# A change to a kernel

A Trainium2 kernel in raw Bass. Each change is traced through the code before it is run; then its result is given, and at the end why.

## The inputs

From the reference program:

~~~python
kernel_name = 'mk_perceiver_d2_seqx_r2_9aad09'
~~~

The reference program's inputs, by name, type and shape:

~~~text
x: float32 [16, 64, 512]
ctx_512: float32 [16, 1601, 256]
L0_xattn_Wq: float32 [512, 512]
L0_xattn_bq: float32 [512]
L0_xattn_Wk: float32 [256, 512]
L0_xattn_bk: float32 [512]
L0_xattn_Wv: float32 [256, 512]
L0_xattn_bv: float32 [512]
L0_xattn_Wo: float32 [512, 512]
L0_xattn_bo: float32 [512]
L0_attn_W_logA: float32 [16, 1, 32]
L0_attn_b_logA: float32 [16, 1]
L0_attn_W_XBC: float32 [16, 160, 32]
L0_attn_b_XBC: float32 [16, 160]
L0_attn_W_gate: float32 [16, 32, 32]
L0_attn_b_gate: float32 [16, 32]
L0_attn_W_out: float32 [512, 512]
L0_attn_b_out: float32 [512]
L0_ffn_router_w: float32 [16, 512]
L0_ffn_router_b: float32 [16]
L0_ffn_w1: float32 [2048, 512]
L0_ffn_b1: float32 [2048]
L0_ffn_w2: float32 [512, 2048]
L0_ffn_b2: float32 [512]
L1_xattn_Wq: float32 [512, 512]
L1_xattn_bq: float32 [512]
L1_xattn_Wk: float32 [256, 512]
L1_xattn_bk: float32 [512]
L1_xattn_Wv: float32 [256, 512]
L1_xattn_bv: float32 [512]
L1_attn_Wq: float32 [512, 64]
L1_attn_Wk: float32 [512, 64]
L1_attn_Wv: float32 [512, 512]
L1_ffn_w_gate: float32 [1536, 512]
L1_ffn_w_up: float32 [1536, 512]
L1_ffn_w_down: float32 [512, 1536]
~~~

## The kernel

This version passes the check below. Parts that the changes do not touch are left out, as marked.

~~~python
from contextlib import ExitStack
import numpy as np
import concourse.bass as bass
from concourse import mybir
F32 = mybir.dt.float32
BF16 = mybir.dt.bfloat16
I16 = mybir.dt.int16
U16 = mybir.dt.uint16
ALU = mybir.AluOpType
ACT = mybir.ActivationFunctionType
AX = mybir.AxisListType.X
P = 128
B, L, D = 16, 64, 512
TOK = B * L
NT = TOK // P
# ... lines 16 to 18 left out
H, DH = 16, D // 16
# ... lines 20 to 24 left out
QW = 401
QUARTERS = [(0, QW)] + [(QW + (QW - 1) * c, QW - 1) for c in range(3)]
NKP = 4 * QW
PTILES = [(n, min(P, NKP - n)) for n in range(0, NKP, P)]
# ... lines 29 to 38 left out
QMAX = 32767.0
class Kit:
    def __init__(self, nc, d, out):
# ... lines 42 to 45 left out
        self.picks = nc.dram_tensor("head_picks", (P, H * P), BF16, kind="Internal").ap()
        self.w1 = nc.dram_tensor("ffn_w1_parts", (4, P, 2, KD, 512), BF16, kind="Internal").ap()
        self.w2 = nc.dram_tensor("ffn_w2_parts", (P, 2, NB, D), BF16, kind="Internal").ap()
        self.queries = nc.dram_tensor("q_rows", (B, P // 4, 4 * 2 * KD * L), BF16, kind="Internal").ap()
        self.scratch = {n: nc.dram_tensor(f"parts_{n}", (P, 2, WCOLS), BF16, kind="Internal").ap()
                        for n in Dequant.MATRICES}
    def sb(self, ctx, name, shape, dt=F32):
        return ctx.enter_context(self.nc.sbuf_tensor(name, shape, dt))
    def ps(self, ctx, name, shape, dt=F32):
        return ctx.enter_context(self.nc.psum_tensor(name, shape, dt))
    def sem(self, ctx, name):
        self.used.append(self.nc.alloc_semaphore(name=name))
        return self.used[-1]
# ... lines 59 to 73 left out
class Norm:
    def __init__(self, k, ctx, name, x, ident, banks, xT, loaded=None, xhat=None, split=None, home=None):
        self.split = split
        self.x, self.ident, self.banks, self.xT = x, ident, banks, xT
# ... lines 78 to 99 left out
    def small_on_vector(self, dve):
        before = NT if self.loaded else 0
# ... lines 102 to 112 left out
        dve.reciprocal(r, root).then_inc(self.s_var, 1)
        dve.wait_ge(self.s_var, 2)
        dve.tensor_tensor(u, r, r, ALU.mult).then_inc(self.s_var, 1)
        dve.wait_ge(self.s_var, 3)
        dve.tensor_tensor(u, u, ve, ALU.mult).then_inc(self.s_var, 1)
        dve.wait_ge(self.s_var, 4)
        dve.tensor_scalar(u, u, -0.5, 1.5, ALU.mult, ALU.add).then_inc(self.s_var, 1)
        dve.wait_ge(self.s_var, 5)
        dve.tensor_tensor(self.rstd[:, :, 0], r, u, ALU.mult).then_inc(self.s_var, 1)
        dve.wait_ge(self.s_var, 6)
    def hat_on_vector(self, dve, tiles):
        for t in tiles:
            dve.tensor_scalar(self.xhat[:, t, :], self.x[:, t, :], self.meanvar[:, t, 0:1],
                              self.rstd[:, t, :], ALU.subtract, ALU.mult).then_inc(self.s_hat, 1)
# ... lines 127 to 156 left out
class SharedNorm(Norm):
# ... lines 158 to 190 left out
    def on_vector(self, dve):
        self.small_on_vector(dve)
        dve.scalar_tensor_tensor(self.shift[:], self.meanvar[:, :, 0], -1.0, self.rstd[:, :, 0], ALU.mult,
                                 ALU.mult).then_inc(self.s_shift, 1)
# ... lines 195 to 200 left out
for _kind, _n in (("K", 0), ("K", 1), ("V", 0), ("K", 2), ("V", 1), ("K", 3), ("V", 2), ("V", 3)):
    if _kind == "K":
        PROJ += [("K", _n, m) for m in range(KD)]
    else:
        PROJ += [("V", (min(P * t + P, NKP) - 1) // QW, t) for t in ((0, 1, 2), (3, 4, 5), (6, 7, 8), (9, 10, 11, 12))[_n]]
# ... lines 206 to 211 left out
NPT = len(PTILES)
NKT = NPT * P
# ... lines 214 to 216 left out
def batch_plan(b):
    slots = []
    for p in range(NPAIR if b < B else 4):
        steps = [("proj", n) for n in range(*SLICES[p])] if b < B - 1 else []
        if b == B - 1:
            steps.append(("tile", p - 1) if p else ("bias", 0))
        if 2 <= NPAIR * b + p < NPAIR * B + 2:
# ... lines 224 to 226 left out
        if b == B and p == 3:
# ... lines 228 to 230 left out
PLANS = [batch_plan(b) for b in range(B + 1)]
# ... lines 232 to 234 left out
def ring_events(b, p):
    g = RING_BASE[b] + sum(1 for s in PLANS[b][:p] for e in s if e[0] != "pv")
    groups = 0
    for e in PLANS[b][p]:
        if e[0] == "pv":
            yield e, None, False
        else:
            yield e, g, groups == EXP_AFTER and b < B
# ... lines 243 to 246 left out
def cross0_batches(k, ident, tri, low, qT, wk, wv, bk, catT, bvT, wo):
    nc, d = k.nc, k.d
    with ExitStack() as ctx:
        stage = k.sb(ctx, "x0_stage", [P, 2, KC, QW])
        chi = k.sb(ctx, "x0_ctx_hi", [P, KC, NKP], BF16)
        clo = k.sb(ctx, "x0_ctx_lo", [P, KC, NKP], BF16)
        qp = k.sb(ctx, "x0_q_rows", [P, 2, 4, 2, KD, L], BF16)
        kT = k.sb(ctx, "x0_kT", [P, 2, 2, KD, NKP], BF16)
        v = k.sb(ctx, "x0_v", [P, 2, NPT, H, 2, DH], BF16)
        prob = k.sb(ctx, "x0_prob", [P, 2, NKP])
# ... lines 257 to 263 left out
        ph_of = [a[:, 0:2 * NKT].bitcast(BF16).rearrange("p (u h n) -> p u h n", u=2, h=2) for a in homes]
        sums_of = [a[:, 2 * NKT:2 * NKT + NPAIR * L].rearrange("p (a q) -> p a q", a=NPAIR) for a in homes]
        shares_of = [a[:, 2 * NKT + NPAIR * L:2 * NKT + NPAIR * L + 4 * L] for a in homes]
# ... lines 267 to 270 left out
        home_x = k.x
# ... lines 272 to 284 left out
        picks = pT[:].rearrange("p u h t n -> p (u h t n)")[:, 0:H * P].rearrange("p (h n) -> p h n", h=H)
# ... lines 286 to 296 left out
        s_pick = k.sem(ctx, "q0_picks_set")
        s_kept = k.sem(ctx, "q0_picks_kept")
# ... lines 299 to 306 left out
        spilled = k.sem(ctx, "x0_q_spilled")
# ... lines 308 to 310 left out
        set_ph = k.sem(ctx, "x0_prob_pad_set")
# ... lines 312 to 314 left out
        hi_done = k.sem(ctx, "x0_hi_done")
        ring_free = k.sem(ctx, "x0_ring_free")
        s_done = k.sem(ctx, "x0_scores_done")
        max_done = k.sem(ctx, "x0_max_done")
        exp_done = k.sem(ctx, "x0_exp_done")
        ph_done = k.sem(ctx, "x0_prob_high_done")
        pl_done = k.sem(ctx, "x0_prob_low_done")
        pl_last = k.sem(ctx, "x0_last_prob_low_done")
        th_in = [k.sem(ctx, f"x0_turned_high_in{n}") for n in range(2)]
        tl_in = [k.sem(ctx, f"x0_turned_low_in{n}") for n in range(2)]
        pv_done = k.sem(ctx, "x0_pv_done")
        inv_done = k.sem(ctx, "x0_inv_done")
        sum_done = k.sem(ctx, "x0_sum_done")
# ... lines 328 to 334 stand in the diff
        PAIRS = NPAIR * B
        LAST = PAIRS - NPAIR
# ... lines 337 to 343 stand in the diff
                if b >= B:
                    return
                if ready is not None:
                    sp.wait_ge(clo_done, ready)
                n0, n = QUARTERS[c]
                sp.dma_start(stage[:, c % 2, :, 0:n], ctxT[:, b, :, n0:n0 + n]).then_inc(ctx_in[c % 2], 16)
            def load_queries(b, free):
                if b >= B:
                    return
                if free is not None:
                    sp.wait_ge(s_done, free)
                for r in range(4):
                    sp.dma_start(qp[32 * r:32 * r + 32, b % 2].rearrange("p a h m q -> p (a h m q)"),
                                 k.queries[b]).then_inc(qp_in[b % 2], 16)
            xv = d["x"].rearrange("(t p) n -> p t n", p=P)
            for n in range(2):
                sp.dma_start(x[:, 4 * n:4 * n + 4, :], xv[:, 4 * n:4 * n + 4, :]).then_inc(s_x[n], 16)
            sp.dma_start(wkf, d["L0_xattn_Wk"].rearrange("(j p) n -> p j n", p=P)).then_inc(s_wkv, 16)
            sp.dma_start(wvf, d["L0_xattn_Wv"].rearrange("(j p) n -> p j n", p=P)).then_inc(s_wkv, 16)
            sp.dma_start(bk[:], d["L0_xattn_bk"]).then_inc(s_wkv, 16)
            sp.dma_start(wq, d["L0_xattn_Wq"].rearrange("(j p) n -> p j n", p=P)).then_inc(s_w, 16)
            sp.dma_start(bq, d["L0_xattn_bq"]).then_inc(s_w, 16)
            load_chunk(0, 0, None)
            load_chunk(0, 1, None)
# ... lines 368 to 376 stand in the diff
                             qT[32 * a:32 * a + 32].rearrange("p b h m q -> p b (h m q)")).then_inc(spilled, 16)
            sp.wait_ge(spilled, 64)
            load_queries(0, None)
            load_queries(1, None)
            load_chunk(1, 0, 3)
            load_chunk(1, 1, 4)
# ... lines 383 to 388 stand in the diff
                    u = g % 2
                    sp.wait_ge(ph_done, g + 1)
                    if g >= 2:
                        sp.wait_ge(pv_done, g - 1)
                    ph = ph_of[g >= LAST]
                    sp.dma_start(pT[:, u, 0], ph[:, u, 0], transpose=True).then_inc(th_in[u], 16)
                    if g < PAIRS - 1:
                        sp.wait_ge(pl_done, g + 1)
                    else:
                        sp.wait_ge(pl_last, 1)
                    sp.dma_start(pT[:, u, 1], ph[:, u, 1], transpose=True).then_inc(tl_in[u], 16)
                    if g == LAST - 3:
                        sp.wait_ge(clo_done, 4 * B)
                        sp.dma_start(bo, d["L0_xattn_bo"].partition_broadcast(P)).then_inc(bo_in, 16)
                    if g == LAST + 2:
                        sp.wait_ge(ring_free, OUT + 1)
                        for n in range(2):
# ... lines 406 to 412 stand in the diff
                        load_queries(b + 1, NPAIR * b)
                    if p == 3:
                        load_chunk(b + 2, 1, 4 * b + 8)
                    if p == 6:
                        load_chunk(b + 2, 2, 4 * b + 9)
                    if p == 7:
# ... lines 419 to 425 stand in the diff
            pool.memset(ident[:], 0.0).then_inc(s_const, 1)
            pool.wait_ge(s_const, 1)
            pool.affine_select(out=ident[:], in_=ident[:], compare_op=ALU.not_equal, fill=1.0, base=0,
                               pattern=[[-1, P]], channel_multiplier=1).then_inc(s_ident, 1)
            for c in range(1, 4):
                pad = slice(QW * c + QW - 1, QW * c + QW)
                pool.memset(chi[:, :, pad], 0.0).then_inc(set_done, 1)
                pool.memset(clo[:, :, pad], 0.0).then_inc(set_done, 1)
            pool.memset(zero[:], 0.0).then_inc(set_done, 1)
            pool.wait_ge(set_done, 7)
            def high_part(b, c, ready):
                n = QUARTERS[c][1]
                pool.wait_ge(ctx_in[c % 2], 16 * (2 * b + (c // 2 + 1)))
                pool.wait_ge(ring_full, ready)
                pool.tensor_tensor(chi[:, :, QW * c:QW * c + n], stage[:, c % 2, :, 0:n],
                                   zero[:].unsqueeze(2).broadcast_to([P, KC, n]), ALU.add).then_inc(chi_done, 1)
            def low_part(b, c):
                n = QUARTERS[c][1]
                at = slice(QW * c, QW * c + n)
                pool.wait_ge(chi_done, 4 * b + c + 1)
                pool.tensor_tensor(clo[:, :, at], stage[:, c % 2, :, 0:n], chi[:, :, at],
# ... lines 447 to 452 stand in the diff
                pool.affine_select(out=picks, in_=picks, compare_op=ALU.not_equal, fill=1.0, base=-32 * n,
                                   pattern=[[-1, H], [0, P]], channel_multiplier=1).then_inc(s_pick, 1)
            pool.memset(tri[:], 1.0).then_inc(s_const, 1)
            pool.memset(low[:], 0.0).then_inc(s_const, 1)
            pool.wait_ge(s_const, 3)
            pool.affine_select(out=tri[:], in_=tri[:], compare_op=ALU.is_ge, fill=0.0, base=0,
                               pattern=[[1, P]], channel_multiplier=-1).then_inc(s_const, 1)
            pool.wait_ge(s_const, 4)
            pool.affine_select(out=tri[:, L:P], in_=tri[:, L:P], compare_op=ALU.is_ge, fill=0.0, base=-L,
                               pattern=[[0, P - L]], channel_multiplier=1).then_inc(s_const, 1)
            pool.affine_select(out=low[:], in_=low[:], compare_op=ALU.is_ge, fill=FAR, base=0,
                               pattern=[[-1, P]], channel_multiplier=1).then_inc(s_const, 1)
# ... lines 465 to 474 stand in the diff
            splits = {0: [("high", 1, 2)], 1: [("low", 1, 2)], 2: [("high", 1, 3)], 3: [("low", 1, 3)],
                      5: [("high", 2, 0)], 6: [("low", 2, 0)], 7: [("high", 2, 1), ("low", 2, 1)]}
            for b in range(B):
                for p in range(NPAIR):
                    g = NPAIR * b + p
                    for part, ahead, c in splits.get(p, ()):
                        if b + ahead < B:
                            if part == "high":
                                high_part(b + ahead, c, ring_number(b + ahead - 1, LAST_USE[c]) + 1)
                            else:
                                low_part(b + ahead, c)
                    if g == PAIRS - 1:
# ... lines 487 to 490 left out
                    ph = ph_of[g >= LAST]
                    pool.tensor_tensor(ph[:, g % 2, 1, 0:NKP], prob[:, g % 2, :], ph[:, g % 2, 0, 0:NKP],
                                       ALU.subtract).then_inc(pl_done, 1)
        @block.tensor
        def _(pe):
# ... lines 496 to 548 left out
            def bias_row(g):
# ... lines 550 to 552 left out
                for i in range(4):
                    last_i = pe.matmul(ring[g % RING][:], bvT[:, i:i + 1].broadcast_to([P, P]), wo[:, i, :],
# ... lines 555 to 563 left out
            def folded(b, g):
# ... lines 565 to 569 left out
                for r in range(2):
                    pe.matmul(ring[g % RING][L * r:L * r + L, 0:4 * L], fold[:].rearrange("p h d -> p (h d)"),
                              sums_of[b == B - 1][:, r::2, :], start=True, stop=True)
                for n in range(4):
                    for r in range(2):
                        for h in range(2):
                            pair = (NPAIR * b + 2 * n + r) % NINV
                            rows = slice(L * r + DH * h, L * r + DH * h + DH)
                            last = pe.matmul(ring[g % RING][rows, 4 * L + L * n:4 * L + L * n + L],
                                             rinv[:, pair:pair + 1].broadcast_to([P, DH]), ident[:, L * h:L * h + L],
# ... lines 580 to 597 left out
            for b, plan in enumerate(PLANS):
                for p in range(len(plan)):
                    if b < B:
                        scores_of(b, p)
                    for e, g, _ in ring_events(b, p):
# ... lines 603 to 609 left out
                        elif e[0] == "out":
                            if e[1] == B - 1:
                                k.keep_busy(pe, ident, score[:, 0:512], 8)
                            folded(e[1], g)
                            if e[1] == B - 1:
# ... lines 615 to 620 left out
        def _(act):
# ... lines 622 to 639 left out
            def high(g):
# ... lines 641 to 643 left out
                elif g == 0:
                    act.wait_ge(set_ph, 4)
                nc.scalar.copy(ph_of[g >= LAST][:, g % 2, 0, 0:NKP], prob[:, g % 2, :]).then_inc(ph_done, 1)
# ... lines 647 to 650 left out
            for b, plan in enumerate(PLANS):
                for p in range(len(plan)):
                    pair = NPAIR * b + p
                    todo = [exps, high] if b < B else []
                    seen = 0
                    for e, g, vector in ring_events(b, p):
# ... lines 657 to 662 left out
                        if e[0] == "out" and b == B - 1:
# ... lines 664 to 666 left out
                        if e[0] == "out":
                            act.wait_ge(hi_done, g)
                            act.wait_ge(ring_full, g + 1)
                            nc.scalar.copy(shares_of[e[1] == B - 1], ring[g % RING][:, 4 * L:8 * L]).then_inc(hi_done, 1)
# ... lines 671 to 678 left out
        def _(dve):
# ... lines 680 to 696 left out
                dve.wait_ge(hi_done, g + 1)
                if kind == "K":
                    n0, w = QW * c, QUARTERS[c][1]
                    dve.scalar_tensor_tensor(
                        kT[:, par, 1, m, n0:n0 + w], ring[g % RING][:, 0:w],
                        bk[:, KD * turned(c) + m:KD * turned(c) + m + 1],
                        kT[:, par, 0, m, n0:n0 + w], ALU.add, ALU.subtract).then_inc(ring_free, 1)
                else:
                    kw = PTILES[m][1]
                    dve.tensor_tensor(v[0:kw, par, m, :, 1, :],
                                      ring[g % RING][0:kw, :].rearrange("p (h d) -> p h d", h=H),
                                      v[0:kw, par, m, :, 0, :], ALU.subtract).then_inc(ring_free, 1)
            def inverse(g):
# ... lines 710 to 716 stand in the diff
                                  ALU.add).then_inc(x_done, 1)
                if t < NT - 1:
                    k.tile_stats(dve, home_x, t, (x_done, t + 1))
                else:
                    dve.wait_ge(x_done, NT)
            def summed(g):
                dve.wait_ge(pv_done, g + 1)
                dve.tensor_reduce(sums_of[g >= LAST][:, g % NPAIR, :], pv[:, 0:2 * L].rearrange("p (s q) -> p q s", s=2), AX,
                                  ALU.add).then_inc(sum_done, 1)
            def low_of_last():
                u = (PAIRS - 1) % 2
                dve.wait_ge(ph_done, PAIRS)
                dve.wait_ge(tl_in[u], 16 * (PAIRS // 2 - 1))
                ph = ph_of[1]
                dve.tensor_tensor(ph[:, u, 1, 0:NKP], prob[:, u, :], ph[:, u, 0, 0:NKP],
                                  ALU.subtract).then_inc(pl_last, 1)
            half = ident[:].rearrange("p (h s d) -> p h s d", h=2, s=2)
            norm.on_vector(dve)
            dve.wait_ge(s_ident, 1)
            dve.tensor_tensor(fold[:], half[:, :, 0, :], half[:, :, 1, :], ALU.add).then_inc(fold_set, 1)
# ... lines 737 to 744 left out
            for n, (m, c) in enumerate(qgroups):
                dve.wait_ge(s_q, n + 1)
                dve.tensor_scalar(qf[:, n % 2, :], quarter[2 + n % 2], bq[:, m:m + 1], float(DH) ** -0.5,
                                  ALU.add, ALU.mult).then_inc(s_qf, 1)
# ... lines 749 to 756 left out
            for c in range(1, 4):
                dve.memset(score[:, 512 * c + QW - 1:512 * c + QW], FAR).then_inc(set_pad, 1)
            dve.wait_ge(set_pad, 3)
            for n in range(NPROJ):
                project_lo(n, 0, n)
            for b, plan in enumerate(PLANS):
                for p in range(len(plan)):
                    pair = NPAIR * b + p
                    if b < B:
                        dve.wait_ge(s_done, pair + 1)
                        dve.tensor_reduce(nmax[:, pair % 2:pair % 2 + 1], scores, mybir.AxisListType.XY, ALU.max,
                                          negate=True).then_inc(max_done, 1)
                    if 3 <= pair < PAIRS + 3:
# ... lines 770 to 777 stand in the diff
                            if vector:
                                project_hi(e[1], 1 - b % 2, g)
                            project_lo(e[1], 1 - b % 2, g)
                        elif e[0] == "out":
                            dve.wait_ge(hi_done, g + 1)
                            dve.tensor_tensor(catT[:, :, L * e[1]:L * e[1] + L],
                                              ring[g % RING][:, 0:4 * L].rearrange("p (n q) -> p n q", n=4),
                                              shares_of[e[1] == B - 1].rearrange("p (n q) -> p n q", n=4), ALU.mult).then_inc(ring_free, 1)
                        elif e[0] in ("tile", "bias"):
                            t = e[1]
                            if e[0] == "bias":
                                dve.wait_ge(bo_in, 16)
                            elif t == 0:
                                dve.wait_ge(ring_free, BIAS + 1)
                            dve.wait_ge(ring_full, g + 1)
                            to, to_add = (kept[t], bo) if t < NT - 1 else (home_x[:, t, :], home_x[:, t, :])
                            if e[0] == "bias":
                                to, to_add = bo, bo
                            for n, done in ((0, hi_done), (D // 2, ring_free)):
                                w = slice(n, n + D // 2)
                                dve.tensor_tensor(to[:, w], ring[g % RING][:, w], to_add[:, w], ALU.add).then_inc(done, 1)
# ... lines 799 to 806 stand in the diff
NS = 64
XA = P + 4
SETS = (6, 0, 2)
def state_space(k, ident, tri, x):
    nc, d = k.nc, k.d
    with ExitStack() as ctx:
        xT = k.sb(ctx, "m_xT", [P, KD, TOK])
        wB = k.sb(ctx, "m_wB", [P, KD, NS])
        wC = k.sb(ctx, "m_wC", [P, KD, NS])
        wXA = k.sb(ctx, "m_wXA", [P, KD, XA])
        wG = k.sb(ctx, "m_wG", [P, KD, P])
        wO = k.sb(ctx, "m_wO", [P, KD, D])
        bB = k.sb(ctx, "m_bB", [P, 2, NPAIR])
# ... lines 820 to 843 left out
        banks = [two[n // 2][:, 512 * (n % 2):512 * (n % 2) + 512] for n in range(8)]
# ... lines 845 to 886 left out
        def _(pool):
# ... lines 888 to 891 left out
            for i in range(16):
# ... lines 893 to 896 left out
                pool.tensor_tensor(fw_parts[:, u, 0], fw[:, u], zero[:].broadcast_to([P, 1024]), ALU.add).then_inc(s_fhi, 1)
# ... lines 898 to 900 left out
        def _(sp):
# ... lines 902 to 911 left out
            sp.dma_start(sel3[:].rearrange("p h n -> p (h n)"), k.picks).then_inc(s_sel3, 16)
# ... lines 913 to 942 left out
        def _(pe):
# ... lines 944 to 965 left out
            for n, (w, g, c) in enumerate(steps):
# ... lines 967 to 971 left out
                for a in range(4):
                    r, half = slice(32 * a, 32 * a + 32), NS * ((a + c) % 2)
                    last = pe.matmul(banks[SETS[n % 3] + a // 2][half:half + NS, :], (wB, wC)[w][r, g, :],
# ... lines 975 to 1003 left out
            for n, (t, g) in enumerate(units):
# ... lines 1005 to 1016 left out
                for a in range(4):
                    half = NS * ((a + t // 4) % 2)
                    r = slice(half, half + NS)
# ... lines 1020 to 1058 left out
        def _(dve):
# ... lines 1060 to 1074 left out
            dve.tensor_scalar(barred[:], tri[:].unsqueeze(1).broadcast_to([P, 4, P]), -BARRED, BARRED,
                              ALU.mult, ALU.add).then_inc(s_bar, 1)
            dve.wait_ge(s_c, 1)
            for n in range(2):
# ... lines 1079 to 1089 left out
                dve.tensor_scalar(minus3[part_rows, c], cum3[part_rows, c], -1.0, None, ALU.mult).then_inc(s_cumT, 1)
# ... lines 1091 to 1095 left out
            def gated(n):
                t, g = units[n]
                dve.wait_ge(s_y, n + 1)
                dve.tensor_tensor(yg[:, g, t * P:(t + 1) * P], banks[6 + n % 2][:, 0:P],
                                  gT[:, g, t * P:(t + 1) * P], ALU.mult).then_inc(s_yg, 1)
            def mixed(n):
# ... lines 1102 to 1105 left out
                for r in range(2):
                    last = dve.tensor_tensor(mix[:, n % 2, r::2, :], dec[:, n % 2, r::2, :],
                                             banks[2 + 2 * (n % 2) + r][:, 0:2 * P].rearrange("p (a i) -> p a i", a=2),
                                             ALU.mult)
# ... lines 1110 to 1128 left out
def block_ffn(k, ident, x, wqk, bqk):
    nc, d = k.nc, k.d
    with ExitStack() as ctx:
# ... lines 1132 to 1158 left out
        banks = [k.ps(ctx, f"f_bank{n}", [P, 512]) for n in range(8)]
# ... lines 1160 to 1185 left out
        AHEAD = 4
        hidden_banks = [banks[n] for n in (3, 4, 5, 7, 2, 6)]
        @block.sync
        def _(sp):
# ... lines 1190 to 1193 left out
            sp.dma_start(sel[:].rearrange("p h n -> p (h n)"), k.picks[0:NB]).then_inc(s_in, 16)
# ... lines 1195 to 1222 left out
        def _(pe):
# ... lines 1224 to 1260 left out
            for n in range(AHEAD - 1):
                hidden(n)
            turned_masks(0)
            hidden(AHEAD - 1)
            pe.wait_ge(s_mtc, 1)
            for n in range(AHEAD):
                masks(n)
            for n in range(AHEAD, len(groups)):
# ... lines 1269 to 1330 left out
        def _(dve):
# ... lines 1332 to 1335 left out
            dve.tensor_reduce(order[:, 0, :], lower[:], AX, ALU.add).then_inc(s_order, 1)
            def tiles(c):
                return slice(4 * c, 4 * c + 4)
            def wide(a):
                return a.unsqueeze(2).broadcast_to([P, 4, NB])
            def softmax(c):
                dve.wait_ge(s_r, c + 1)
                z, p, s = logit[:, tiles(c), :], prob[:, tiles(c), :], stat[:, :, tiles(c)]
                dve.tensor_tensor(z, banks[2 + 4 * c][:, 0:4 * NB].rearrange("p (t n) -> p t n", t=4),
                                  rb[:].unsqueeze(1).broadcast_to([P, 4, NB]), ALU.add).then_inc(s_v[c], 1)
                dve.wait_ge(s_v[c], 1)
                dve.tensor_reduce(s[:, 0], z, AX, ALU.max).then_inc(s_v[c], 1)
# ... lines 1348 to 1350 left out
                dve.tensor_reduce(s[:, 1], p, AX, ALU.add).then_inc(s_v[c], 1)
                dve.wait_ge(s_v[c], 4)
                dve.reciprocal(s[:, 2], s[:, 1]).then_inc(s_v[c], 1)
                dve.wait_ge(s_v[c], 5)
                dve.tensor_tensor(p, p, wide(s[:, 2]), ALU.mult).then_inc(s_v[c], 1)
            def compared(c):
                p = prob[:, tiles(c), :]
                dve.wait_ge(s_v[c], 6)
                dve.tensor_tensor(beats[:, 0], p.unsqueeze(2).broadcast_to([P, 4, NB, NB]),
                                  p.unsqueeze(3).broadcast_to([P, 4, NB, NB]), ALU.is_ge).then_inc(s_v[c], 1)
            def below(c):
                dve.wait_ge(s_v[c], 7)
                dve.tensor_tensor(beats[:, 1], beats[:, 0], lower[:].unsqueeze(1).broadcast_to([P, 4, NB, NB]),
                                  ALU.mult).then_inc(s_v[c], 1)
            def beaten(c):
                dve.wait_ge(s_v[c], 8)
                dve.tensor_reduce(rank[:, 0, tiles(c), :], beats[:, 1], AX, ALU.add).then_inc(s_v[c], 1)
            def beating(c):
                dve.wait_ge(s_v[c], 8)
                dve.tensor_reduce(rank[:, 1, tiles(c), :], beats[:, 1].rearrange("p t i j -> p t j i"), AX,
                                  ALU.add).then_inc(s_v[c], 1)
            def masked_of(c):
# ... lines 1373 to 1377 left out
                dve.scalar_tensor_tensor(mask[:, tiles(c), :], rank[:, 2, tiles(c), :], float(NB - 1 - TOPK),
                                         order[:].broadcast_to([P, 4, NB]), ALU.add, ALU.is_lt).then_inc(s_v[c], 1)
            def turned_mask(c):
                dve.wait_ge(s_mtt, c + 1)
                dve.tensor_scalar(maskT[:, 512 * c:512 * c + 512], banks[c][0:NB, :], -1.0, OFF,
                                  ALU.add, ALU.mult).then_inc(s_mtc, 1)
# ... lines 1384 to 1431 left out
        banks = [k.ps(ctx, f"yq_bank{n}", [P, 512]) for n in range(8)]
# ... lines 1433 to 1495 left out
def cross1_batches(k, ident, x, qk, cq, cT, cT_in, cn, cn_in):
    nc, d = k.nc, k.d
    with ExitStack() as ctx:
# ... lines 1499 to 1644 left out
        def _(dve):
            def tile(u, par, scores, products):
                if scores:
                    dve.wait_ge(s_s, u + 1)
                    dve.tensor_reduce(stat[:, par, 0:1], score[:, 0:NK], AX, ALU.max).then_inc(s_m, 1)
# ... lines 1650 to 1657 left out
                if products:
                    other = 1 - par
                    dve.wait_ge(s_e, u)
                    dve.reciprocal(rinv[:], stat[:, other, 3:4]).then_inc(s_inv, 1)
                    dve.wait_ge(s_inv, u)
                    dve.wait_ge(s_pv, u)
                    dve.tensor_scalar(o[:], pv[:, 0:CD], rinv[:], None, ALU.mult).then_inc(s_o, 1)
# ... lines 1665 to 1673 left out
def self1(k, ident, low, x, wug, wd, w_in):
    nc, d = k.nc, k.d
    with ExitStack() as ctx:
# ... lines 1677 to 1685 left out
        banks = [k.ps(ctx, f"s_bank{n}", [P, 512]) for n in range(8)]
# ... lines 1687 to 1792 left out
        def _(dve):
# ... lines 1794 to 1798 left out
            for c in range(2):
                part = slice(HALF * c, HALF * c + HALF)
                dve.wait_ge(s_s, c + 1)
                dve.tensor_tensor(sc[:, part, :], banks[4 + c][:].rearrange("p (t n) -> p t n", t=HALF),
                                  low[:].unsqueeze(1).broadcast_to([P, HALF, P]), ALU.add).then_inc(s_sc, 1)
                dve.wait_ge(s_sc, c + 1)
                dve.tensor_reduce(stat[:, 0, part], sc[:, part, :], AX, ALU.max).then_inc(s_m, 1)
                dve.wait_ge(s_m, c + 1)
                dve.tensor_scalar(stat[:, 1, part], stat[:, 0, part], -float(DQ) ** -0.5, None, ALU.mult).then_inc(s_b, 1)
# ... lines 1808 to 1812 left out
            dve.reciprocal(stat[:, 3, :], stat[:, 2, :]).then_inc(s_r, 1)
            dve.wait_ge(s_r, 1)
            for t in range(NT):
                dve.wait_ge(s_o, t + 1)
                dve.scalar_tensor_tensor(x[:, t, :], banks[2 + t % 2][:], stat[:, 3, t:t + 1], x[:, t, :],
                                         ALU.mult, ALU.add).then_inc(s_x, 1)
                k.tile_stats(dve, x, t, (s_x, t + 1))
NF = 1536
MF = NF // P
QB = 32
WCOLS = NF * D // P
class Dequant:
# ... lines 1825 to 1827 left out
    FIRST = 5
    def __init__(self, k, ctx, stage):
# ... lines 1830 to 1837 left out
        self.s_unit = k.sem(ctx, "w_units")
# ... lines 1839 to 1844 left out
        for n, name in enumerate(self.MATRICES):
            src = k.d[name].rearrange("(o p) c -> p o c", p=P)
            for a in range(MF):
                j, og = (a // (MF // 4), a % (MF // 4)) if n < 2 else (a, 0)
# ... lines 1849 to 1851 left out
    def front_at(self, i):
        if i < self.EARLY:
            return self.FIRST + 27 * i // self.EARLY
# ... lines 1855 to 1892 left out
    def front_on_vector(self, dve, i):
# ... lines 1894 to 1899 left out
        dve.tensor_reduce(s, blocks, AX, ALU.max, apply_absolute_value=True).then_inc(self.s_unit, 1)
        dve.wait_ge(self.s_unit, 6 * i + 1)
        dve.tensor_scalar(s, s, 1.0 / 7.0, 1e-12, ALU.mult, ALU.max).then_inc(self.s_unit, 1)
        dve.wait_ge(self.s_unit, 6 * i + 2)
        dve.reciprocal(inv, s).then_inc(self.s_unit, 1)
        dve.wait_ge(self.s_unit, 6 * i + 3)
        dve.tensor_tensor(blocks, blocks, inv.unsqueeze(2).broadcast_to([P, 512 // QB, QB]),
                          ALU.mult).then_inc(self.s_unit, 1)
# ... lines 1908 to 1911 left out
    def multiply_on_gpsimd(self, pool, i):
        blocks = self.w[:, i % self.SLOTS, :].rearrange("p (b n) -> p b n", n=QB)
        pool.wait_ge(self.s_unit, 6 * i + 6)
        pool.tensor_tensor(blocks, blocks, self.scale[:, i % self.SLOTS, 0].unsqueeze(2).broadcast_to([P, 512 // QB, QB]),
                           ALU.mult).then_inc(self.s_back, 1)
# ... lines 1917 to 1925 left out
def quant_ffn(k, ident, x, wug, wd, s_w):
    nc, d = k.nc, k.d
    with ExitStack() as ctx:
        up = k.sb(ctx, "g_up", [P, MF, TOK])
        gate = k.sb(ctx, "g_gate", [P, MF, TOK])
# ... lines 1931 to 1934 left out
        osplit = wug[:].rearrange("p a b n -> p (a b n)").rearrange("p (h m n) -> p h m n", h=2, m=MF)
        NB_T = 4
        tmp = wug[:, 1].rearrange("p h n -> p (h n)").bitcast(F32)[:, 0:NB_T * TOK].rearrange("p (a n) -> p a n", a=NB_T)
        whole = [a[:].rearrange("p m n -> p (m n)").bitcast(I16).rearrange("p (m n s) -> p m n s", m=MF, s=2)[:, :, :, 0]
                 for a in (up, gate)]
        fraction = tmp.rearrange("p a n -> p (a n)").bitcast(U16).rearrange("p (a n s) -> p a n s", a=NB_T, s=2)[:, :, :, 0]
        amax = k.sb(ctx, "g_amax", [P, 5, 2 * MF])
        peak = k.sb(ctx, "g_peak", [P, 5, 2])
        unit = k.sb(ctx, "g_unit", [P, 5, 4])
        big = k.sb(ctx, "g_round", [P, 1])
        shift = k.sb(ctx, "g_shift", [P, NT])
        banks = [k.ps(ctx, f"g_bank{n}", [P, 512]) for n in range(8)]
# ... lines 1947 to 1949 left out
        s_spread = k.sem(ctx, "g_peak_spread")
        s_peak = k.sem(ctx, "g_peak")
        s_all = k.sem(ctx, "g_peak_all")
        s_unit = k.sem(ctx, "g_unit")
# ... lines 1954 to 1963 left out
        s_am2 = k.sem(ctx, "g_product_absmax")
        s_h1 = k.sem(ctx, "g_silu_rounded")
        s_h2 = k.sem(ctx, "g_hidden_out")
        s_am3 = k.sem(ctx, "g_out_absmax")
        s_o1 = k.sem(ctx, "g_out_rounded")
        s_oh = k.sem(ctx, "g_out_high")
        s_ol = k.sem(ctx, "g_out_low")
        s_y = k.sem(ctx, "g_y_full")
        s_x = k.sem(ctx, "g_x_done")
        s_st = k.sem(ctx, "g_stored")
        norm = Norm(k, ctx, "g", x, ident, banks, None, xhat=xhat)
        block = ctx.enter_context(nc.Block())
        groups = [(1, m + a, c) for m in range(0, MF, 2) for c in range(2) for a in range(2)]
# ... lines 1977 to 1985 stand in the diff
            out = k.out.rearrange("(t p) n -> p t n", p=P)
            for t in range(NT):
                sp.wait_ge(s_x, t + 1)
                sp.dma_start(out[:, t, :], x[:, t, :]).then_inc(s_st, 16)
            sp.wait_ge(s_st, 16 * NT)
        @block.gpsimd
        def _(pool):
            pool.memset(big[:], ROUND).then_inc(s_big, 1)
            pool.wait_ge(s_peak, 1)
            pool.partition_all_reduce(peak[:, 0, 1:2], peak[:, 0, 0:1], P, bass.bass_isa.ReduceOp.max).then_inc(s_all, 1)
        @block.tensor
        def _(pe):
            def spread(n):
                pe.wait_ge(s_peak, n + 1)
                pe.transpose(banks[0][:, P * (n - 1):P * n], peak[:, n, 0:1].broadcast_to([P, P]),
                             ident[:]).then_inc(s_spread, 1)
            k.keep_busy(pe, ident, banks[7], 15)
            for t in range(NT):
                norm.turn_on_tensor(pe, t, (norm.s_hat, t + 1) if t < NT // 2 else (s_hat2, t - NT // 2 + 1))
            pe.wait_ge(norm.s_xT, 1)
            k.keep_busy(pe, ident, banks[0], 18)
            for n, (w, m, c) in enumerate(groups):
                if n in (0, 2):
                    pe.wait_ge(s_xl, NT // 2 if n == 0 else NT)
                if n in (0, half):
                    pe.wait_ge(s_w[w], 16)
                if n >= NB_G:
                    pe.wait_ge(s_am, n - NB_G + 1)
                wt = wug[:, w].rearrange("p h (j n) -> p h j n", j=KD)
                for i, (hw, hx) in enumerate(TERMS):
                    for j in range(KD):
                        last = pe.matmul(banks[2 + n % NB_G][:], wt[:, hw, j, m * P:(m + 1) * P],
                                         xs[:, hx, j, 512 * c:512 * c + 512],
                                         start=(i == 0 and j == 0), stop=(i == 2 and j == KD - 1))
# ... lines 2020 to 2027 stand in the diff
            pe.wait_ge(s_unit, 13)
            pe.wait_ge(s_w[2], 16)
            for n, (m, at) in enumerate(HALVES):
                pe.wait_ge(s_ol, n + 1)
                for t in range(at.start // P, at.stop // P):
                    for i, (hh, hw) in enumerate(TERMS):
                        last = pe.matmul(banks[t][:], osplit[:, hh, m, t * P:(t + 1) * P], wd[:, hw, m, :],
                                         start=(m == 0 and i == 0), stop=(m == MF - 1 and i == 2))
                    if m == MF - 1:
                        last.then_inc(s_y, 1)
        @block.scalar
        def _(act):
# ... lines 2040 to 2047 left out
            for t in range(NT):
                act.wait_ge(norm.s_turned, t + 1)
                nc.scalar.activation(uT[:, :, t * P:(t + 1) * P], banks[t][:].rearrange("p (j n) -> p j n", j=KD),
                                     ACT.Identity, bias=big[:], scale=unit[:, 0, 1:2]).then_inc(norm.s_xT, 1)
            def hidden(n):
                w, m, c = groups[n]
                act.wait_ge(s_ug, n + 1)
                nc.scalar.mul((up, gate)[w][:, m, 512 * c:512 * c + 512], banks[2 + n % NB_G][:],
                              unit[:, 0, 0:1]).then_inc(s_ugc, 1)
            def rounded(dst, src, n, done):
                nc.scalar.activation(dst, src, ACT.Identity, bias=big[:], scale=unit[:, n, 1:2]).then_inc(done, 1)
            def chain(c):
                if c < MF:
# ... lines 2061 to 2063 left out
                if 1 <= c <= MF:
# ... lines 2065 to 2068 left out
                    nc.scalar.activation(tmp[:, i % NB_T, :], whole[1][:, i, :], ACT.Sigmoid,
                                         scale=unit[:, 1, 0:1]).then_inc(s_sg, 1)
# ... lines 2071 to 2074 left out
            for n in range(half):
                hidden(n)
            for m in range(MF):
                hidden(half + 2 * m)
                hidden(half + 2 * m + 1)
                for c in STEPS[m]:
                    chain(c)
            for m in range(AHEAD):
                silu(m)
            act.wait_ge(s_unit, 10)
            for m in range(MF):
                rounded(up[:, m, :], up[:, m, :], 3, s_u1)
                if 1 <= m and AHEAD + m - 1 < MF:
                    silu(AHEAD + m - 1)
            act.wait_ge(s_unit, 15)
            for m, at in HALVES:
                rounded(gate[:, m, at], gate[:, m, at], 4, s_o1)
        @block.vector
        def _(dve):
            def peak_of(n, a):
                dve.tensor_reduce(peak[:, n, 0:1], a, AX, ALU.max).then_inc(s_peak, 1)
            def whole_peak(n):
                dve.wait_ge(s_spread, n)
                dve.tensor_reduce(peak[:, n, 1:2], banks[0][:, P * (n - 1):P * n], AX, ALU.max).then_inc(s_all, 1)
                dve.wait_ge(s_all, n + 1)
            def unit_of(n, count):
                dve.tensor_scalar(unit[:, n, 0:1], peak[:, n, 1:2], 1.0 / QMAX, 1e-12, ALU.mult, ALU.max).then_inc(s_unit, 1)
                dve.wait_ge(s_unit, count)
                dve.reciprocal(unit[:, n, 1:2], unit[:, n, 0:1]).then_inc(s_unit, 1)
            norm.small_on_vector(dve)
            dve.scalar_tensor_tensor(shift[:], norm.meanvar[:, :, 0], -1.0, norm.rstd[:, :, 0], ALU.mult,
                                     ALU.mult).then_inc(s_shift, 1)
            norm.hat_on_vector(dve, range(NT // 2))
            dve.wait_ge(norm.s_hat, NT // 2)
            for n, done in ((0, norm.s_hat), (1, s_hat2)):
                dve.wait_ge(done, NT // 2)
                part = slice(NT // 2 * n, NT // 2 * n + NT // 2)
                dve.tensor_reduce(amax[:, 0, part], xhat[:, part, :], AX, ALU.max,
                                  apply_absolute_value=True).then_inc(s_am2, 1)
            dve.wait_ge(s_am2, 2)
            peak_of(0, amax[:, 0, 0:NT])
            dve.wait_ge(s_all, 1)
# ... lines 2117 to 2124 left out
            def absmax(n):
                w, m, c = groups[n]
                dve.wait_ge(s_ugc, n + 1)
                dve.tensor_reduce(amax[:, 3 - 2 * w, 2 * m + c:2 * m + c + 1], (up, gate)[w][:, m, 512 * c:512 * c + 512],
                                  AX, ALU.max, apply_absolute_value=True).then_inc(s_am, 1)
            for n in range(half):
                absmax(n)
            dve.wait_ge(s_am, half)
            peak_of(1, amax[:, 1, :])
            absmax(half)
            whole_peak(1)
            unit_of(1, 3)
            def chain(c):
                if 2 <= c <= MF + 1:
                    i = c - 2
                    dve.wait_ge(s_sg, i + 1)
                    dve.tensor_scalar(tmp[:, i % NB_T, :], tmp[:, i % NB_T, :], 65535.0 / 65536.0, ROUND / 65536.0,
                                      ALU.min, ALU.add).then_inc(s_s2, 1)
                    dve.wait_ge(s_s2, i + 1)
                    dve.tensor_tensor(gate[:, i, :], fraction[:, i % NB_T, :], whole[1][:, i, :],
                                      ALU.mult).then_inc(s_gs, 1)
                if c >= 3:
                    i = c - 3
                    dve.wait_ge(s_gs, i + 1)
                    dve.tensor_reduce(amax[:, 2, i:i + 1], gate[:, i, :], AX, ALU.max,
                                      apply_absolute_value=True).then_inc(s_am2, 1)
            for m in range(MF):
# ... lines 2152 to 2176 stand in the diff
            dve.tensor_tensor(unit[:, 3, 2:3], unit[:, 2, 0:1], unit[:, 3, 0:1], ALU.mult).then_inc(s_unit, 1)
            dve.wait_ge(s_unit, 11)
            dve.tensor_scalar(unit[:, 3, 3:4], unit[:, 3, 2:3], 1.0 / QMAX, None, ALU.mult).then_inc(s_unit, 1)
            def out_peak(m):
                dve.tensor_reduce(amax[:, 4, m:m + 1], gate[:, m, :], AX, ALU.max,
                                  apply_absolute_value=True).then_inc(s_am3, 1)
            for m in range(MF):
                dve.wait_ge(s_h1, m + 1)
                dve.wait_ge(s_u1, m + 1)
                dve.tensor_tensor(gate[:, m, :], whole[1][:, m, :], whole[0][:, m, :], ALU.mult).then_inc(s_h2, 1)
                dve.wait_ge(s_h2, m + 1)
                out_peak(m)
            dve.wait_ge(s_am3, MF)
            peak_of(4, amax[:, 4, 0:MF])
            whole_peak(4)
            dve.wait_ge(s_unit, 12)
            dve.tensor_scalar(unit[:, 4, 0:1], peak[:, 4, 1:2], unit[:, 3, 3:4], 1e-12, ALU.mult,
                              ALU.max).then_inc(s_unit, 1)
            dve.wait_ge(s_unit, 13)
            dve.reciprocal(unit[:, 4, 2:3], unit[:, 4, 0:1]).then_inc(s_unit, 1)
            dve.wait_ge(s_unit, 14)
            dve.tensor_tensor(unit[:, 4, 1:2], unit[:, 4, 2:3], unit[:, 3, 2:3], ALU.mult).then_inc(s_unit, 1)
# ... lines 2199 to 2204 left out
            for t in range(NT):
                dve.wait_ge(s_y, t + 1)
                dve.scalar_tensor_tensor(x[:, t, :], banks[t][:], unit[:, 4, 0:1], x[:, t, :], ALU.mult,
                                         ALU.add).then_inc(s_x, 1)
def cross0(k, ident, tri, low, x):
    d = k.d
    with ExitStack() as c0:
        catT = k.sb(c0, "catT", [P, 4, TOK])
        bvT = k.sb(c0, "bvT", [P, 4])
        qT = x[:].rearrange("p t n -> p (t n)").bitcast(BF16).rearrange("p (b h m q) -> p b h m q", b=B, h=2, m=KD)
# ... lines 2215 to 2219 left out
def build(nc, d, out):
    k = Kit(nc, d, out)
    with ExitStack() as ctx:
# ... lines 2223 to 2237 left out
        wd = k.sb(ctx, "g_wd", [P, 2, MF, D], BF16)
# ... lines 2239 to 2268 left out
    ctx = i["ctx_512"]
# ... lines 2270 to 2302 left out
def kernel(**inputs):
# ... lines 2304 to 2312 left out
    return r.results[0]["out"].reshape(B, L, D)
~~~

## The check

Each version is built for the chip and then run in the instruction-level simulator with its race detector on. The run must end, and the outputs must be finite and agree with the reference within bounds. A version can fail by a data race, a semaphore race, a deadlock, NaN or inf, wrong values, a read of memory that it has not written, or a refusal by the build. The simulator fills memory that was never written with NaN and refuses most reads of bytes that still belong to an earlier tile.

## Change 1, to the kernel above

~~~diff
--- before.py
+++ after.py
@@ -328,7 +328,7 @@
         fold_set = k.sem(ctx, "x0_fold_set")
         wo_in = k.sem(ctx, "x0_wo_in")
         bo_in = k.sem(ctx, "o0_bo_in")
-        x_in = k.sem(ctx, "o0_x_in")
+        x_in = [k.sem(ctx, f"o0_x_in{n}") for n in range(2)]
         x_done = k.sem(ctx, "o0_x_done")
         block = ctx.enter_context(nc.Block())
         ctxT = d["ctxT"].rearrange("b (j p) n -> p b j n", p=P)
@@ -337,7 +337,8 @@
         OUTS = [next(g for e, g, _ in ring_events(b + 1, 2) if e[0] == "out") for b in range(B)]
         OUT = OUTS[B - 2]
         BIAS = next(g for e, g, _ in ring_events(B - 1, 0) if e[0] == "bias")
-        X_BEHIND = {2: (0,), 3: (1, 2), 4: (3,), 5: (4, 5), 6: (6, 7)}
+        X_BEHIND = {2: (0,), 3: (1, 2), 4: (3,), 5: (4, 5), 7: (6, 7)}
+        X_EARLY = 6
         @block.sync
         def _(sp):
             def load_chunk(b, c, ready):
@@ -368,9 +369,6 @@
             sp.dma_start(bvT[:], d["L0_xattn_bv"]).then_inc(bv_in, 16)
             load_chunk(0, 2, 1)
             load_chunk(0, 3, 2)
-            sp.wait_ge(s_pick, 4)
-            sp.dma_start(k.picks, picks.rearrange("p h n -> p (h n)")).then_inc(s_kept, 16)
-            sp.wait_ge(s_kept, 16)
             sp.wait_ge(s_qlo, len(qgroups))
             for a in range(4):
                 sp.dma_start(k.queries[:, :, 512 * a:512 * a + 512].rearrange("b p n -> p b n"),
@@ -383,6 +381,9 @@
             load_chunk(1, 2, 5)
             load_chunk(1, 3, 6)
             sp.dma_start(wo[:], d["L0_xattn_Wo"].rearrange("t p n -> p t n")).then_inc(wo_in, 16)
+            sp.wait_ge(s_pick, 4)
+            sp.dma_start(k.picks, picks.rearrange("p h n -> p (h n)")).then_inc(s_kept, 16)
+            sp.wait_ge(s_kept, 16)
             for b in range(B):
                 for p in range(NPAIR):
                     g = NPAIR * b + p
@@ -406,7 +407,7 @@
                             sp.wait_ge(th_in[n], 16 * (LAST // 2))
                             sp.wait_ge(tl_in[n], 16 * (LAST // 2))
                     for t in X_BEHIND.get(g - LAST, ()):
-                        sp.dma_start(home_x[:, t, :], xv[:, t, :]).then_inc(x_in, 16)
+                        sp.dma_start(home_x[:, t, :], xv[:, t, :]).then_inc(x_in[t >= X_EARLY], 16)
                     if p == 1:
                         load_chunk(b + 2, 0, 4 * b + 7)
                     if p == 2 and b:
@@ -419,7 +420,8 @@
                         load_chunk(b + 2, 3, 4 * b + 10)
             sp.wait_ge(wo_in, 16)
             sp.wait_ge(bo_in, 16)
-            sp.wait_ge(x_in, 16 * NT)
+            sp.wait_ge(x_in[0], 16 * X_EARLY)
+            sp.wait_ge(x_in[1], 16 * (NT - X_EARLY))
             sp.wait_ge(bv_in, 16)
         @block.gpsimd
         def _(pool):
@@ -447,6 +449,10 @@
                                    ALU.subtract).then_inc(clo_done, 1)
             for c in range(4):
                 low_part(0, c)
+            pool.wait_ge(spilled, 64)
+            for u in range(2):
+                for h in range(2):
+                    pool.memset(ph_of[0][:, u, h, NKP:NKT], 0.0).then_inc(set_ph, 1)
             pool.memset(picks, 0.0).then_inc(s_pick, 1)
             for n in range(3):
                 pool.wait_ge(s_pick, n + 1)
@@ -465,10 +471,6 @@
             pool.wait_ge(s_const, 6)
             pool.affine_select(out=low[:, 0:L], in_=low[:, 0:L], compare_op=ALU.is_ge, fill=FAR, base=L - 1,
                                pattern=[[0, L]], channel_multiplier=-1).then_inc(s_const, 1)
-            pool.wait_ge(spilled, 64)
-            for u in range(2):
-                for h in range(2):
-                    pool.memset(ph_of[0][:, u, h, NKP:NKT], 0.0).then_inc(set_ph, 1)
             for c in range(2):
                 high_part(1, c, ring_number(0, LAST_USE[c]) + 1)
                 low_part(1, c)
@@ -710,7 +712,7 @@
                 dve.wait_ge(exp_done, g + 1)
                 dve.reciprocal(rinv[:, g % NINV:g % NINV + 1], rsum[:, g % NINV:g % NINV + 1]).then_inc(inv_done, 1)
             def residual(t):
-                dve.wait_ge(x_in, 16 * NT)
+                dve.wait_ge(x_in[t >= X_EARLY], 16 * (X_EARLY if t < X_EARLY else NT - X_EARLY))
                 if t < NT - 1:
                     dve.wait_ge(ring_free, next(g for e, g, _ in ring_events(B - 1, t + 1) if e[0] == "tile") + 1)
                 dve.tensor_tensor(home_x[:, t, :], home_x[:, t, :], kept[t] if t < NT - 1 else bo,
@@ -770,8 +772,8 @@
                         summed(pair - 3)
                     if b == B and p == 0:
                         low_of_last()
-                    if b == B and p < 2:
-                        for t in ((0, 1, 2, 3), (4, 5))[p]:
+                    if b == B and p < 3:
+                        for t in ((0, 1, 2), (3,), (4,))[p]:
                             residual(t)
                     for e, g, vector in ring_events(b, p):
                         if e[0] == "proj":
@@ -799,8 +801,8 @@
                     if b < B:
                         inverse(pair)
                     if b == B and p == 2:
-                        residual(NT - 2)
-                        residual(NT - 1)
+                        for t in range(5, NT):
+                            residual(t)
             k.tile_stats(dve, home_x, NT - 1, (ring_free, RING_BASE[B + 1]))
 def load_x_again(k, sp, x, s_in):
     sp.dma_start(x[:], k.d["x"].rearrange("(t p) n -> p t n", p=P)).then_inc(s_in, 16)
@@ -1977,9 +1979,8 @@
         groups += [(0, m, c) for m in range(MF) for c in range(2)]
         half = len(groups) // 2
         NB_G = 6
-        FIRST = MF - 1
-        AHEAD = 3
-        STEPS = [range((MF + 3) * m // FIRST, (MF + 3) * (m + 1) // FIRST) if m < FIRST else () for m in range(MF)]
+        AHEAD = 1
+        STEPS = [range((MF + 3) * m // MF, (MF + 3) * (m + 1) // MF) for m in range(MF)]
         HALVES = [(0, slice(0, 512)), (0, slice(512, TOK))] + [(m, slice(0, TOK)) for m in range(1, MF)]
         @block.sync
         def _(sp):
@@ -2020,8 +2021,7 @@
                 last.then_inc(s_ug, 1)
                 if n == half:
                     spread(1)
-                if n == half + 2 * FIRST:
-                    spread(2)
+            spread(2)
             spread(3)
             spread(4)
             k.keep_busy(pe, ident, banks[1], 12)
@@ -2152,25 +2152,23 @@
                 for n in (half + 2 * m, half + 2 * m + 1):
                     if n > half:
                         absmax(n)
-                    if n == half + 2 * FIRST:
-                        whole_peak(2)
-                        dve.wait_ge(s_unit, 4)
-                        dve.tensor_scalar(unit[:, 2, 2:3], peak[:, 2, 1:2], unit[:, 1, 0:1], 2.0 ** -16 / QMAX,
-                                          ALU.mult, ALU.mult).then_inc(s_unit, 1)
-                        dve.wait_ge(s_unit, 5)
-                        dve.tensor_scalar(unit[:, 2, 0:1], unit[:, 2, 2:3], 1e-12, None, ALU.max).then_inc(s_unit, 1)
-                        dve.wait_ge(s_unit, 6)
-                        dve.reciprocal(unit[:, 2, 3:4], unit[:, 2, 0:1]).then_inc(s_unit, 1)
-                        dve.wait_ge(s_unit, 7)
-                        dve.tensor_scalar(unit[:, 2, 1:2], unit[:, 2, 3:4], unit[:, 1, 0:1], 2.0 ** -16,
-                                          ALU.mult, ALU.mult).then_inc(s_unit, 1)
                 for c in STEPS[m]:
                     chain(c)
-                if m == FIRST - 1:
-                    dve.wait_ge(s_am2, 2 + MF)
-                    peak_of(2, amax[:, 2, 0:MF])
+            dve.wait_ge(s_am2, 2 + MF)
+            peak_of(2, amax[:, 2, 0:MF])
             dve.wait_ge(s_am, len(groups))
             peak_of(3, amax[:, 3, :])
+            whole_peak(2)
+            dve.wait_ge(s_unit, 4)
+            dve.tensor_scalar(unit[:, 2, 2:3], peak[:, 2, 1:2], unit[:, 1, 0:1], 2.0 ** -16 / QMAX,
+                              ALU.mult, ALU.mult).then_inc(s_unit, 1)
+            dve.wait_ge(s_unit, 5)
+            dve.tensor_scalar(unit[:, 2, 0:1], unit[:, 2, 2:3], 1e-12, None, ALU.max).then_inc(s_unit, 1)
+            dve.wait_ge(s_unit, 6)
+            dve.reciprocal(unit[:, 2, 3:4], unit[:, 2, 0:1]).then_inc(s_unit, 1)
+            dve.wait_ge(s_unit, 7)
+            dve.tensor_scalar(unit[:, 2, 1:2], unit[:, 2, 3:4], unit[:, 1, 0:1], 2.0 ** -16,
+                              ALU.mult, ALU.mult).then_inc(s_unit, 1)
             whole_peak(3)
             unit_of(3, 9)
             dve.wait_ge(s_unit, 10)
~~~

### Trace

1. Hunks in the diff's order.
- a. `x_in` becomes two semaphores.
- b. In `X_BEHIND`, tiles 6 and 7 move from key 6 to key 7; `X_EARLY = 6`.
- c. The spill of `picks` (`s_pick`, `s_kept`, DRAM `k.picks`) leaves its place before the query spill.
- d. It returns after the `wo` load, just before the batch loop.
- e. The `home_x` loads increment `x_in[t >= X_EARLY]`.
- f. The final SP waits are split over both semaphores.
- g, h. GpSimd's `spilled` wait and four pad memsets (`set_ph`) move ahead of the `picks` memset.
- i. `residual` waits on the semaphore of its group.
- j, k. The `residual` calls are respread over p = 0, 1, 2 of b = B.
- l. `FIRST` goes, `AHEAD` drops from 3 to 1, `STEPS` covers all m.
- m. `spread(2)` moves behind the matmul loop.
- n. `peak_of(2)`, `whole_peak(2)` and the `unit[:, 2]` chain move behind the DVE loop.

2. Numbers. NT = 1024/128 = 8. The loop uses p up to 7 and `folded` takes pairs 2n+r for n < 4, so NPAIR = 8, PAIRS = 128, LAST = 120. MF = 12, groups = 24 + 24, half = 24.

3. Hunks a, b, e, f, i: counts. g − LAST runs 0..7, so key 7 is reached at g = 127. Tiles 0..5 give `x_in[0]` 6 × 16 = 96; tiles 6 and 7 give `x_in[1]` 32. `residual` waits 96 for t < 6 and 16 × 2 = 32 otherwise. The Trainium skill, "DMA: Bandwidth & Descriptors", warns that a partial count on a shared semaphore can be filled by a later DMA. Both waits take the full total of their semaphore, so no such mix arises. A bool indexes the list as 0 or 1.

4. Can the later load of tiles 6 and 7 close a cycle? SP at g = 127 waits `ph_done` 128, `pv_done` 126 and `pl_last` 1, then issues them. `low_of_last()` runs on DVE at b = B, p = 0, before any `residual`. The first wait on `x_in[1]` is `residual(6)` at the end of p = 2. Residuals 0..2 wait on loads issued by g = 125. No cycle. The loads stay behind the g = LAST + 2 waits that free `home_x`, and later is the safe direction.

5. Hunks j, k: order. The calls are 0,1,2 at p = 0; 3 at p = 1; 4 at p = 2; then 5, 6, 7 after the events of p = 2. `x_done` rises in tile order, so `(x_done, t + 1)` and `x_done` NT still match. `residual(7)` keeps its place. Does tile 5 come too late? The "out" event of b = B writes `catT`, not `home_x`. The "tile" event for t = 7 adds into `home_x[:, 7, :]` only; line 228 is left out, but it belongs to p = 3, after these calls as before.

6. Hunks c, d, g, h: cycle? SP now spills queries after `s_qlo`, with no wait on `s_pick`. GpSimd waits `spilled` 64 after `low_part(0, 0..3)`. Those feed `clo_done` 1..4, needed by `load_chunk(0, 2, 1)` and onward. Afterwards SP waits `clo_done` 5 and 6, from `low_part(1, 0..1)`, then `s_pick` 4, which GpSimd gave earlier in its stream. `tri` and `low` are now built after `spilled`; they are masks used in later phases. `s_ident` is still given first. `s_qlo` comes from the DVE query stage, whose printed lines wait on `s_ident` and `s_q`; the rest is left out. No printed wait makes `spilled` depend on GpSimd work now behind it.

7. `picks` aliases `pT`. The first write to `pT` as probabilities is the transpose at g = 0, issued by SP after `sp.wait_ge(s_kept, 16)`, which still stands before the loop. The spill reads after `s_pick` 4: one memset and three selects. The DRAM readers in `state_space` and `block_ffn` are issued on SP after the same wait. The pad memsets keep `pool.wait_ge(spilled, 64)` directly before them, so `qT` has been read out. They touch `ph_of[0]`, the next memset touches `pT`: disjoint names. Does g = 0 now wait on `wo`? Only the issue precedes it.

8. Hunk l: STEPS. 15m/12 gives m=0: c 0; m=3: 3,4; m=10: 12; m=11: 13,14. All c in 0..14 are covered once. DVE `chain(13)` handles i = 11 and amax index 10; `chain(14)` amax index 11. `s_am2` reaches 2 + 12 = 14 before `peak_of(2)`. The `tmp` slot i % 4 keeps the same distance in c on both engines, since both read the same `STEPS`. The ACT chain waits at lines 2061 to 2074 are left out. Each c now runs at the same or a later m, so `tmp` is written no earlier against the PE's reads of `wug[:, 1]`, which end at n = 23.

9. Hunk m: PSUM bank 0. `spread(1)` writes columns 0:128 at n = 24; `whole_peak(1)` reads after `s_spread` 1. `spread(2)` waits `s_peak` 3, `spread(3)` waits `s_peak` 4. DVE order is now `peak_of(2)`, `peak_of(3)`, `whole_peak(2)`, the unit chain, `whole_peak(3)`. Peak counts: 1, 2, 3, 4 for n = 0..3, matching.

10. Is the read in `whole_peak(2)` ordered against `spread(3)`? Before the change, `whole_peak(2)` ran at n = 46 and waited `s_all` 3, before `peak_of(3)` gave `s_peak` 4, so PE's write of `banks[0][:, 256:384]` followed the read of `banks[0][:, 128:256]`. Now `peak_of(3)` increments `s_peak` to 4 first. PE then issues `spread(3)` with only that wait. DVE next waits `s_spread` 2 and reads `banks[0][:, 128:256]`. No semaphore links that read to the write of `spread(3)`: PE never waits on `s_all`. `banks[0]` is one `[P, 512]` fp32 tensor, one 2 KiB bank, and both accesses span all 128 partitions. The Trainium skill, "PSUM — Partial Sum Buffer", states that a TensorE write and a VectorE read in one bank and quadrant collide even on disjoint columns, and that guarding goes by bank. Both are released within one transpose of each other, so overlap is likely. The bytes are disjoint, but the bank is shared: a bank conflict with nothing ordering it.

11. `spread(4)` waits `s_peak` 5, given after `whole_peak(3)` has waited `s_all` 4, so that pair is ordered. `s_all` counts 1 (GpSimd), 2, 3, 4 in order. `s_unit`: 4 after `unit_of(1, 3)`, then 5..8, then `unit_of(3, 9)` gives 9 and 10, consistent with the waits.

12. `AHEAD = 1`. ACT runs `silu(0)`, waits `s_unit` 10, then `rounded(up m)` with `silu(m)` for m = 1..11: all twelve. DVE waits `s_h1` and `s_u1` m + 1. The body of `silu` is left out, so its wait for `unit[:, 2, 1:2]` (count 8) cannot be quoted; that value is reached without ACT work beyond the loop.

13. Weighing. The `x_in`, `picks` and count changes close on printed lines. The one fault is step 10: `whole_peak(2)` against `spread(3)` in bank 0, unordered on every schedule. It escapes only if the detector compares bytes alone. The forecast is a PSUM bank conflict reported as a data race.

Verdict before the run: it fails with a data race (chance of passing: 42 in 100).

### Result

The version failed with a data race.

~~~text
PsumBankConflict: PSUM bank conflict (core 0): DVE READ(g_bank0) and the earlier PE WRITE(g_bank0) both use PSUM bank 0, partitions 0-31, and nothing orders them: the earlier instruction is PE instruction #12433 and engine DVE is only synchronized with PE instructions through #12432.
Prior Instruction I-22433 :  PE Matmult wait:S[g_peak]>=4 out=[dt.float32@g_bank0_set+256:[[512, 128], [1, 128]]] in=[dt.float32@ident_set:[[128, 128], [1, 128]], dt.float32@g_peak_set+6:[[10, 128], [0, 128]]] start_tensor_calc=True stop_tensor_calc=True is_transpose=True tile_size=(128, 128) tile_position=(0, 0)  update:S[g_peak_spread]++1
Current Instruction I-23211 : DVE TensorReduce wait:S[g_peak_spread]>=2 out=[dt.float32@g_peak_set+5:[[10, 128], [1, 1]]] in=[dt.float32@g_bank0_set+128:[[512, 128], [1, 128]]] op=AluOpType.max axis=AxisListType.X  update:S[g_peak_all]++1
~~~

## Trying a fix

Step 10 found it: the prior `PE Matmult` waiting `g_peak` 4 is `spread(3)` at `g_bank0` +256, and the current `DVE TensorReduce` at +128 is `whole_peak(2)`. In this patch `peak_of(3)` is to follow that read's completion. Moving it keeps `spread(2)` behind the loop and needs no new semaphore.

~~~diff
--- before.py
+++ after.py
@@ -2157,7 +2157,7 @@
             dve.wait_ge(s_am2, 2 + MF)
             peak_of(2, amax[:, 2, 0:MF])
+            whole_peak(2)
             dve.wait_ge(s_am, len(groups))
             peak_of(3, amax[:, 3, :])
-            whole_peak(2)
             dve.wait_ge(s_unit, 4)
             dve.tensor_scalar(unit[:, 2, 2:3], peak[:, 2, 1:2], unit[:, 1, 0:1], 2.0 ** -16 / QMAX,
~~~

`whole_peak(2)` ends with a wait for `s_all` 3, so its read is complete before `peak_of(3)` raises `s_peak` to 4 and releases `spread(3)`. `spread(2)` needs only `s_peak` 3, so no cycle forms, and all counts stay the same. The remaining risk is a later fault in left-out lines, such as those of `silu` under `AHEAD = 1`; the message shows none, and the printed counts close. Chance of passing: 88 in 100.

The patched version passed the check.

The pass confirms that holding `peak_of(3)` until `whole_peak(2)` has finished removes the conflict; the patched version was not run on a chip. The patch cures the fault. It gives up `peak_of(3)` going ahead of `whole_peak(2)`, which could overlap the PE's `spread(2)`. A wait of the PE for `s_all` 3 before the transpose of `spread(3)` would keep that. Hunks a to l passed only together, so none is proven alone.

## Why change 1 failed

The rule comes from the Trainium skill, "PSUM — Partial Sum Buffer": two engines on one bank and quadrant collide even on disjoint columns, so the order has to go by bank and quadrant. Before the change, `dve.wait_ge(s_all, n + 1)` at the end of `whole_peak(2)` stood ahead of `peak_of(3)`.

A chip would be harmed where the two overlap: by that page the run ends with status 1004 and the reader mostly gets wrong data, here a quantisation peak (not run).

The trace in hindsight. Step 10 decided it and holds: it named both accesses, their columns, the two waits and the missing order.

The result settles the doubt of step 13: the detector compares banks, not bytes alone. "Overlap is likely" in step 10 concerns chip timing and was not tested.

Steps 2, 5, 6, 8 and 12 rested on left-out lines: the value of `NPAIR`, the tile event at p = 3, the query stage, the ACT `chain` waits and the body of `silu`. The patched version alters none of those places, and the check found no fault there.

To carry over. When a producer is moved ahead of a PSUM access, check whether its semaphore now releases another engine's access, read or write, to the same bank and quadrant before the first has finished. Disjoint columns do not separate the two.
